# MoE layer, causal ALiBi attention and second MoE layer, macaron style

A Trainium2 kernel in raw Bass, and a series of changes to it. Each change is traced through the code, then its result is given.

The activations `x` of 16 sequences stay in SBUF while `macaron` runs a top-2 mixture-of-experts layer, an attention layer and a second mixture-of-experts layer over them. Each layer is a `nc.Block()` with one instruction stream per engine, and semaphores order the streams. Attention is a pipeline over steps -3 to 16: in one step the engines normalise one sequence, project and split another, take score maxima of a third and exponentiate a fourth, with the middle steps in a hardware loop. The small matrix products of all stages (transposes, projections, output) share one PSUM bank, `side_ps`. The tensor engine counts its fills in `turned`, the draining engine counts its reads in `side_read`, and `use(b, what)` gives the number of each use.

## The inputs

The reference program's inputs, by name, type and shape:

~~~text
L0_attn_x: float32 [16, 512, 128]
L0_attn_Wq: float32 [128, 128]
L0_attn_bq: float32 [128]
L0_attn_Wk: float32 [128, 128]
L0_attn_bk: float32 [128]
L0_attn_Wv: float32 [128, 128]
L0_attn_bv: float32 [128]
L0_attn_Wo: float32 [128, 128]
L0_attn_bo: float32 [128]
L0_ffn_Wr: float32 [8, 128]
L0_ffn_We: float32 [8, 128, 128]
~~~

## The kernel

This version passes the check below. Parts that the changes do not touch are left out, as marked.

~~~python
from contextlib import ExitStack
import numpy as np
import concourse.bass as bass
from concourse import mybir
F32 = mybir.dt.float32
U32 = mybir.dt.uint32
BF16 = mybir.dt.bfloat16
ALU = mybir.AluOpType
ACT = mybir.ActivationFunctionType
AX = mybir.AxisListType
P = 128
NSEQ, S, D = 16, 512, 128
T = S // P
H, HD = 16, 8
E, TOP_K = 8, 2
CAP = int(S * TOP_K / E * 1.5) + 1
EPS = 1e-5
DMA = 16
Q_PARTS = [0, 0, 0, 1, 1, 2]
K_PARTS = [1, 0, 2, 0, 1, 0]
PART_TERMS = [[slice(0, 3), slice(3, 5), slice(5, 6)], [slice(1, 6, 2), slice(0, 5, 4), slice(2, 3)]]
HEAD_ROWS = len(Q_PARTS) * HD
ALIBI_ROW = HEAD_ROWS
FAR_ROW = ALIBI_ROW + 3
SHIFT_ROW = FAR_ROW + 1
FINE_ROW = SHIFT_ROW + 1
FINE = 12
FINES = -(-P // FINE)
SIDE = 64
assert FINE_ROW + FINES == SIDE
PAIRS = H // 2
GROUPS = H // 4
VW = 32
VS = 16
def bf16_parts(a, n):
    parts, rest = [], np.asarray(a, np.float64)
    for _ in range(n):
        bits = rest.astype(np.float32).view(np.uint32)
        bits = (bits + 0x7FFF + ((bits >> 16) & 1)) & np.uint32(0xFFFF0000)
        parts.append((bits >> 16).astype(np.uint16))
        rest = rest - bits.view(np.float32).astype(np.float64)
    return parts
def after(b, n):
    return not isinstance(b, int) or b > n
class Consts:
    def __init__(self, nc, ctx):
# ... lines 47 to 54 left out
        self.placed = ctx.enter_context(nc.semaphore("consts_placed"))
        self.N_PLACED = 2 * DMA
        def place(name, data, dtype):
            src = nc.inline_tensor(np.ascontiguousarray(data), name + "_const")
            dst = ctx.enter_context(nc.sbuf_tensor(name, list(data.shape), dtype))
            src = src.ap() if dtype == F32 else src.ap().bitcast(dtype)
            self.loads.append((dst, src))
            return dst
# ... lines 63 to 93 left out
def moe_layer(nc, tag, x, consts, Wr, We, x_in=None, out=None, ahead=None):
    with ExitStack() as ctx:
        def sb(name, shape, dt=F32):
            return ctx.enter_context(nc.sbuf_tensor(f"{tag}_{name}", shape, dt))
        def ps(name, shape):
            return ctx.enter_context(nc.psum_tensor(f"{tag}_{name}", shape, F32))
        def sem(name):
            return ctx.enter_context(nc.semaphore(f"{tag}_{name}"))
# ... lines 102 to 110 left out
        L = sb("L", [P, T, E])
# ... lines 112 to 124 left out
        HE = E // 2
# ... lines 126 to 146 left out
        RT, GAP, PICKED = 12, 4, 7
# ... lines 148 to 154 left out
        def xt(b, t):
            return x[:, bass.ds((b * T + t) * D, D)]
        def sequence(b):
            return x[:, bass.ds(b * (T * D), T * D)].rearrange("p (t d) -> p t d", d=D)
        def added(b, t, e):
            n = b * T + t
            if isinstance(n, int) and n == 0 and e < 2:
                return e + 1
            if isinstance(n, int) and n == NSEQ * T - 1 and e >= 2:
                return n * HE + e + 1
            return n * HE + (-1, 1, 4, 6)[e]
        def halves_summed(b, t):
            n = b * T + t
            return 1 if isinstance(n, int) and n == 0 else n * 3
        def all_steps(eng, step):
            step(-1, 1, 0, False, True, True)
            step(0, 0, 1, True, True, True)
            with eng.Fori(0, NSEQ // 2 - 2) as i:
                step(2 * i + 1, 1, i + 1, True, True, True)
                step(2 * i + 2, 0, i + 2, True, True, True)
            step(NSEQ - 3, 1, NSEQ // 2 - 1, True, True, True)
            step(NSEQ - 2, 0, NSEQ // 2, True, True, False)
            step(NSEQ - 1, 1, NSEQ // 2, True, False, False)
        @block.sync
        def _(sp):
            if x_in is not None:
                src = x_in.rearrange("b (t p) d -> p (b t) d", p=P)
                def load(b, u):
                    sp.dma_start(sequence(b), src[:, bass.ds(b * T, T), :]).then_inc(x_loaded[u], DMA)
                load(0, 0)
                for dst, c in consts.loads:
# ... lines 186 to 197 left out
            if out is not None:
                dst = out.rearrange("b (t p) d -> p (b t) d", p=P)
                with sp.Fori(0, NSEQ - 1) as b:
                    sp.wait_ge(part_step, b * (3 * T) + (3 * T + 1))
                    sp.dma_start(dst[:, bass.ds(b * T, T), :], sequence(b)).then_inc(stored, DMA)
                sp.wait_ge(part_step, NSEQ * 3 * T)
                sp.dma_start(dst[:, (NSEQ - 1) * T:NSEQ * T, :], sequence(NSEQ - 1)).then_inc(stored, DMA)
                sp.wait_ge(stored, NSEQ * DMA)
        @block.tensor
        def _(pe):
            def turn_h(b, par):
                pe.wait_ge(hn_done, b + 1)
                if after(b, 0):
                    pe.wait_ge(hT_copied, b)
                for t in range(T):
                    mm = nc.tensor.transpose(hT_ps[:, t * P:(t + 1) * P], hn[:, t, :], consts.ident)
                mm.then_inc(hT_out, 1)
            def logits(b, par):
                pe.wait_ge(hT_copied, b + 1)
                if after(b, 0):
                    pe.wait_ge(route_step, b * RT)
                for t in range(T):
                    mm = nc.tensor.matmul(route_ps[:, 0, t, :], hT[par][:, t * P:(t + 1) * P], wrT[:],
                                          start=True, stop=True)
                mm.then_inc(logits_out, 1)
            def places(b):
                pe.wait_ge(route_step, b * RT + PICKED)
                nc.tensor.matmul(route_ps[:, 1, :, :], consts.before_b, picks[:], start=True, stop=False)
                for s in range(1, T):
                    mm = nc.tensor.matmul(route_ps[:, 1, s:T, :], consts.ones_b, picks[:, 0:T - s, :],
                                          start=False, stop=(s == T - 1))
                mm.then_inc(places_out, 1)
            def experts_lo(b, par, t):
                if after(b, 0):
                    pe.wait_ge(acc_step, added(b - 1, t, HE - 1))
                nc.tensor.matmul(lo_ps[t][:], hT[par][:, t * P:(t + 1) * P], we[:, 0:HE, :],
                                 start=True, stop=True).then_inc(lo_out, 1)
            def experts_hi(b, par, t):
                if after(b, 0) or t >= 2:
                    pe.wait_ge(scaled_done, b * T + t - 1)
                nc.tensor.matmul(hi_ps[t % 2][:], hT[par][:, t * P:(t + 1) * P], we[:, HE:E, :],
                                 start=True, stop=True).then_inc(hi_out, 1)
            def step(b, par, half, this, next1, next2):
                if next1:
                    turn_h(b + 1, 1 - par)
                if this:
                    experts_lo(b, par, 0)
                    experts_hi(b, par, 0)
                if next1:
                    logits(b + 1, 1 - par)
                if this:
                    for t in (1, 2):
                        experts_lo(b, par, t)
                        experts_hi(b, par, t)
                    experts_lo(b, par, 3)
                if next1:
                    places(b + 1)
                if this:
                    experts_hi(b, par, 3)
# ... lines 257 to 259 left out
        @block.scalar
        def _(act):
            def normalise(b, par):
                act.wait_ge(nmr_done, b + 1)
                if after(b, 0):
                    act.wait_ge(hT_out, b)
                for t in range(T):
                    ins = nc.scalar.activation(hn[:, t, :], xt(b, t), ACT.Identity,
                                               bias=nmr[:, t:t + 1], scale=rstd[:, t:t + 1])
                ins.then_inc(hn_done, 1)
            def copy_hT(b, par):
                act.wait_ge(hT_out, b + 1)
                if after(b, 1):
                    act.wait_ge(hi_out, (b - 1) * T)
                nc.scalar.activation(hT[par][:], hT_ps[:], ACT.Copy).then_inc(hT_copied, 1)
            def exp_gap(b):
                act.wait_ge(route_step, b * RT + GAP)
                nc.scalar.activation(egap[:], gap[:], ACT.Exp).then_inc(egap_done, 1)
            def scale_products(b, par, t):
                act.wait_ge(hi_out, b * T + t + 1)
                if after(b, 0) or t >= 2:
                    act.wait_ge(part_step, halves_summed(b, t - 2) if t >= 2 else halves_summed(b - 1, t + T - 2))
                if t == 0:
                    act.wait_ge(route_step, b * RT + RT)
                for e in range(HE):
                    ins = nc.scalar.activation(scaled[t % 2][:, e, :], hi_ps[t % 2][:, e, :], ACT.Copy,
                                               scale=gates[par][:, t, HE + e:HE + e + 1])
                ins.then_inc(scaled_done, 1)
            def step(b, par, half, this, next1, next2):
                if next1:
                    copy_hT(b + 1, 1 - par)
                if after(b, 0):
                    scale_products(b - 1, 1 - par, 3)
                if this:
                    scale_products(b, par, 0)
                    scale_products(b, par, 1)
                if next2:
                    normalise(b + 2, par)
                if next1:
                    exp_gap(b + 1)
                if this:
                    scale_products(b, par, 2)
# ... lines 302 to 304 left out
        @block.gpsimd
        def _(pool):
            def take_root(b):
                pool.wait_ge(eps_added, b + 1)
                if after(b, 0):
                    pool.wait_ge(hn_done, b)
                nc.gpsimd.tensor_tensor(rstd[:], veps[:], consts.half_neg, ALU.pow).then_inc(rstd_done, 1)
            def sum_parts(b, t):
                n = b * T + t
                pool.wait_ge(scaled_done, n + 1)
                nc.gpsimd.tensor_tensor(part2[t % 2][:], scaled[t % 2][:, 0:2, :], scaled[t % 2][:, 2:4, :],
                                        ALU.add).then_inc(part_step, 1)
                if t > 0:
                    add_parts(b, t - 1)
                elif after(b, 0):
                    add_parts(b - 1, T - 1)
                pool.wait_ge(part_step, halves_summed(b, t))
                nc.gpsimd.tensor_tensor(part1[t % 2][:], part2[t % 2][:, 0, :], part2[t % 2][:, 1, :],
                                        ALU.add).then_inc(part_step, 1)
            def add_parts(b, t):
                pool.wait_ge(part_step, (b * T + t) * 3 + 2)
                pool.wait_ge(acc_step, added(b, t, HE - 1))
                nc.gpsimd.tensor_tensor(xt(b, t), xt(b, t), part1[t % 2][:], ALU.add).then_inc(part_step, 1)
            def step(b, par, half, this, next1, next2):
                if next2:
                    take_root(b + 2)
                if this:
                    for t in range(T):
                        sum_parts(b, t)
            pool.wait_ge(consts.placed, consts.N_PLACED)
            take_root(0)
            if ahead:
# ... lines 337 to 340 left out
        def _(dve):
            def statistics(b, par, half):
                if x_in is not None:
                    dve.wait_ge(x_loaded[par], half * DMA + DMA)
                if after(b, 0):
                    dve.wait_ge(nmr_done, b)
                for t in range(T):
                    ins = nc.vector.bn_stats(bn[:, t, :], xt(b, t))
                ins.then_inc(bn_done, 1)
            def aggregate(b):
                dve.wait_ge(bn_done, b + 1)
                dve.sem_inc(dve_passed, 1)
                for t in range(T):
                    ins = nc.vector.bn_aggr(mean_var[:, t, :], bn[:, t, :])
                ins.then_inc(stats_done, 1)
            def add_eps(b):
                dve.wait_ge(stats_done, b + 1)
                if after(b, 0):
                    dve.wait_ge(rstd_done, b)
                nc.vector.tensor_scalar(veps[:], mean_var[:, :, 1], EPS, 0.0, ALU.add, ALU.add).then_inc(eps_added, 1)
            def shift_mean(b):
                dve.wait_ge(rstd_done, b + 1)
                nc.vector.scalar_tensor_tensor(out=nmr[:], in0=mean_var[:, :, 0], scalar=-1.0, in1=rstd[:],
                                               op0=ALU.mult, op1=ALU.mult).then_inc(nmr_done, 1)
            def over_e(a):
                return a.to_broadcast([P, T, E])
            number = consts.number.unsqueeze(1).to_broadcast([P, T, E])
            def route(b, par, n):
# ... lines 369 to 392 left out
                elif n == 4:
                    dve.wait_ge(route_step, done + 6)
                    nc.vector.tensor_tensor(picks[:], first[:], second[:], ALU.add).then_inc(route_step, 1)
                elif n == 5:
                    dve.wait_ge(egap_done, b + 1)
                    nc.vector.tensor_scalar(den[:], egap[:], 1.0, 2.0, ALU.add, ALU.mult).then_inc(route_step, 1)
                    nc.vector.tensor_tensor(g2[:], second[:], over_e(egap[:].unsqueeze(2)), ALU.mult).then_inc(
                        route_step, 1)
                elif n == 6:
                    dve.wait_ge(route_step, done + 9)
                    nc.vector.reciprocal(w1[:], den[:])
                    nc.vector.tensor_tensor(g12[:], g2[:], first[:], ALU.add).then_inc(route_step, 1)
                elif n == 7:
                    dve.wait_ge(route_step, done + 10)
# ... lines 407 to 416 left out
            def add_expert(b, par, t, e):
                if e > 0:
                    dve.wait_ge(acc_step, added(b, t, e - 1))
                nc.vector.scalar_tensor_tensor(out=xt(b, t), in0=lo_ps[t][:, e, :],
                                               scalar=gates[par][:, t, e:e + 1], in1=xt(b, t),
                                               op0=ALU.mult, op1=ALU.add).then_inc(acc_step, 1)
            ROUTE_AFTER = {(1, 0): [0], (1, 1): [1], (1, 2): [2], (1, 3): [3], (2, 0): [4], (2, 2): [5],
                           (2, 3): [6], (3, 0): [7], (3, 3): [8]}
            def step(b, par, half, this, next1, next2):
                if next2:
                    statistics(b + 2, par, half)
                for t in range(T):
                    if this:
                        dve.wait_ge(lo_out, b * T + t + 1)
                        if t == 0:
                            dve.wait_ge(route_step, b * RT + RT)
                            dve.wait_ge(hn_done, b + 1)
                    for k in range(HE):
                        if this and k % 2 == 0:
                            add_expert(b, par, t, k // 2)
                        elif this and t > 0:
                            add_expert(b, par, t - 1, 2 + k // 2)
                        elif this and after(b, 0):
                            add_expert(b - 1, 1 - par, T - 1, 2 + k // 2)
                        if next1:
                            for n in ROUTE_AFTER.get((t, k), []):
                                route(b + 1, 1 - par, n)
                        if next2 and (t, k) == (0, 0):
                            aggregate(b + 2)
                        if next2 and (t, k) == (0, 1):
                            add_eps(b + 2)
                        if next2 and (t, k) == (1, 0):
                            shift_mean(b + 2)
# ... lines 450 to 455 left out
            for e in (2, 3):
                add_expert(NSEQ - 1, 1, T - 1, e)
SIDE_WORK = [
    {2: "project_q", 4: "shift_hi", 8: "project_k"},
    {1: "turn_o1", 6: "project_v"},
    {1: "turn_o", 6: "shift_lo", 10: "output"},
    {1: "turn_o0", 8: "turn_h"},
]
PREPARE = {(0, 5): "split_q0", (0, 6): "split_q1", (0, 7): "split_q2", (0, 8): "split_q3",
           (0, 10): "split_k0", (1, 0): "split_k1", (1, 1): "split_k2", (1, 2): "split_k3", (2, 5): "add_bias"}
NORMALISE = {(2, 0): "statistics", (2, 1): "aggregate", (2, 2): "add_eps", (2, 3): "take_root", (2, 7): "shift_mean",
             (2, 8): "normalise0", (2, 9): "normalise1", (2, 10): "normalise2", (3, 0): "normalise3"}
PV_AFTER = {3: 0, 5: 1, 7: 2, 9: 3}
MAX_UNITS = 11
EXP_UNITS = 10
MASK_UNITS = 4
def max_unit(n):
    return [(3, [0]), (3, [1]), (3, [2]), (3, [3]), (2, [0]), (2, [1]), (2, [2]), (2, [3]),
            (1, [0, 1]), (1, [2, 3]), (0, [0, 1, 2, 3])][n]
def exp_unit(n):
    if n < 4:
        return [(n, 0, 0)]
    if n < 8:
        return [(n - 4, 1, 0), (n - 4, 3, 3 * P)]
    return [(2 * (n - 8), 2, 0), (2 * (n - 8) + 1, 2, 2 * P)]
class AttentionOperands:
    def __init__(self, nc, ctx, consts, Wq, bq, Wk, bk, Wv, bv, Wo, bo):
        def sb(name, shape, dt=F32):
            return ctx.enter_context(nc.sbuf_tensor(f"att_{name}", shape, dt))
# ... lines 485 to 493 left out
        self.weights_in = ctx.enter_context(nc.semaphore("att_weights_in"))
        self.rows_in = ctx.enter_context(nc.semaphore("att_rows_in"))
        self.v_set = ctx.enter_context(nc.semaphore("att_v_set"))
        self.N_WEIGHTS, self.N_ROWS, self.N_V = 8 * DMA, 8 * DMA, 6
    def load(self, eng):
# ... lines 499 to 505 left out
        for i in range(2):
            for ab in range(2):
                r = ab * SIDE
                eng.dma_start(self.q_st[i][r + ALIBI_ROW:r + SIDE], self.consts.q_rows).then_inc(self.rows_in, DMA)
                eng.dma_start(self.k_st[i][r + ALIBI_ROW:r + SIDE], self.consts.k_rows[ab]).then_inc(self.rows_in, DMA)
    def set_v(self, pool):
        for i in range(2):
            self.nc.gpsimd.memset(self.v[i][:], 0.0).then_inc(self.v_set, 1)
        pool.wait_ge(self.v_set, 2)
        for i in range(2):
            for ab in range(2):
                one = ab * VS + HD
                self.nc.gpsimd.memset(self.v[i][:, :, :, ab, one:one + 1], 1.0).then_inc(self.v_set, 1)
def attention(nc, x, consts, ops):
    scratch = nc.dram_tensor("qk_parts", [2, 2, len(Q_PARTS), 2, HD, PAIRS, S], BF16, kind="Internal").ap()
    w, q_st, k_st, v = ops.w, ops.q_st, ops.k_st, ops.v
    bq_col, bk_col, bv_col, bo_rows = ops.bq_col, ops.bk_col, ops.bv_col, ops.bo_rows
    with ExitStack() as ctx:
        def sb(name, shape, dt=F32):
            return ctx.enter_context(nc.sbuf_tensor(f"att_{name}", shape, dt))
        def ps(name, shape):
            return ctx.enter_context(nc.psum_tensor(f"att_{name}", shape, F32))
        def sem(name):
            return ctx.enter_context(nc.semaphore(f"att_{name}"))
        def both(f):
            return [f(0), f(1)]
# ... lines 532 to 535 left out
        hn = sb("hn", [P, T, D])
        hT = both(lambda i: sb(f"hT{i}", [P, S]))
        qk = both(lambda i: sb(f"qk{i}", [P, S]))
        rest = both(lambda i: sb(f"rest{i}", [P, S]))
        parts = both(lambda i: sb(f"parts{i}", [P, 3, S], BF16))
        neg_max = both(lambda i: sb(f"neg_max{i}", [P, 2, 2, PAIRS // 2, T], BF16))
        shift = sb("shift", [T * H // 2, P], BF16)
        probs = both(lambda i: sb(f"probs{i}", [P, EXP_UNITS, S]))
        oT = sb("oT", [P, S])
        rden = sb("rden", [P, T, PAIRS])
        bv_cols = sb("bv_cols", [P, P])
        out_bias = sb("out_bias", [P, D])
        o = sb("o", [P, T, D])
        o_fm = sb("o_fm", [P, S])
        RING = 3
        max_ps = [ps(f"max{i}", [P, S]) for i in range(RING)]
        exp_ps = [ps(f"exp{i}", [P, S]) for i in range(RING)]
        pv_ps = ps("pv", [P, S])
        side_ps = ps("side", [P, S])
        bias_scaled = sem("bias_scaled")
        bv_spread, bias_out, bias_ready = sem("bv_spread"), sem("bias_out"), sem("bias_ready")
        pool_passed, dve_passed = sem("pool_passed"), sem("dve_passed")
        bn_done, stats_done, eps_added = sem("bn_done"), sem("stats_done"), sem("eps_added")
        rstd_done = sem("rstd_done")
        nmr_done = sem("nmr_done")
        hn_done = sem("hn_done")
        bias_added = sem("bias_added")
        split_step = both(lambda s: sem(f"split_step{s}"))
        scratch_in = both(lambda i: both(lambda s: sem(f"scratch_in{i}{s}")))
        stack_in = both(lambda i: both(lambda hf: sem(f"stack_in{i}{hf}")))
        shift_in = both(lambda i: both(lambda hf: sem(f"shift_in{i}{hf}")))
        SCRATCH_DMAS = 3
        STACK_DMAS = 5
        SHIFT_DMAS = 1
        max_out = sem("max_out")
        max_read = sem("max_read")
        exp_out = sem("exp_out")
        exp_done = sem("exp_done")
        masked = sem("masked")
        pv_out = sem("pv_out")
        pv_read = sem("pv_read")
        turned = sem("turned")
        side_read = sem("side_read")
        rden_done = sem("rden_done")
        NM, NE, NK = GROUPS * MAX_UNITS, GROUPS * EXP_UNITS, GROUPS * MASK_UNITS
        HALVES = GROUPS // 2
        order = [what for g in SIDE_WORK for what in g.values()]
        def present(b, what):
            if not isinstance(b, int):
                return True
            offset = {"turn_h": 3, "project_q": 2, "project_k": 2, "project_v": 1, "shift_lo": 1, "shift_hi": 0,
                      "turn_o1": -1, "turn_o": -1, "output": -1, "turn_o0": 0}[what]
            return 0 <= b + offset < NSEQ
        L = len(order)
        before = {-3: 0}
        for n in range(-2, NSEQ + 2):
            before[n] = before[n - 1] + sum(present(n - 1, what) for what in order)
        def use(b, what):
            here = order[:order.index(what) + 1]
            if isinstance(b, int):
                return before[b] + sum(present(b, w) for w in here)
            return b * L + (before[2] - 2 * L + len(here))
        block = ctx.enter_context(nc.Block())
        def xt(b, t):
            return x[:, bass.ds((b * T + t) * D, D)]
        def sequence(b):
            return x[:, bass.ds(b * (T * D), T * D)].rearrange("p (t d) -> p t d", d=D)
        def all_steps(eng, step):
            for b in range(-3, 2):
                step(b, b % 2, b // 2)
            with eng.Fori(1, NSEQ // 2 - 2) as i:
                step(2 * i, 0, i)
                step(2 * i + 1, 1, i)
            for b in range(NSEQ - 4, NSEQ + 1):
                step(b, b % 2, b // 2)
        def there(b):
            return not isinstance(b, int) or 0 <= b < NSEQ
        def walk(b, par, half, on_max=None, on_exp=None, on_pv=None, on_side=None, on_prepare=None):
            for g in range(GROUPS):
                for n in range(MAX_UNITS):
                    if on_max and there(b + 1):
                        on_max(b + 1, 1 - par, half + par, g, n)
                    if on_exp and n < EXP_UNITS and there(b):
                        on_exp(b, par, half, g, n)
                    if on_prepare and (g, n) in PREPARE and there(b + 2):
                        on_prepare(b + 2, par, half + 1, PREPARE[g, n])
                    if on_prepare and (g, n) in NORMALISE and there(b + 3):
                        on_prepare(b + 3, 1 - par, half + par + 1, NORMALISE[g, n])
                    if on_side and n in SIDE_WORK[g] and present(b, SIDE_WORK[g][n]):
                        on_side(b, par, half, SIDE_WORK[g][n])
                    if on_pv and n in PV_AFTER:
                        if g > 0 and there(b):
                            on_pv(b, par, g - 1, PV_AFTER[n])
                        if g == 0 and there(b - 1):
                            on_pv(b - 1, 1 - par, GROUPS - 1, PV_AFTER[n])
        def dve_splits(b, which):
            return isinstance(b, int) and b == 0 and which == "k"
        def split(eng, ops_of, passed, b, par, half, what):
            s, n = int(what[-2] == "k"), int(what[-1])
            if n == 0:
                eng.wait_ge(side_read, use(b - 2, "project_k" if s else "project_q"))
                if after(b, 0):
                    eng.wait_ge(scratch_in[1 - par][s], (half + par) * (SCRATCH_DMAS * DMA))
                eng.sem_inc(passed, 1)
# ... lines 640 to 652 left out
        def _(sp):
            def store_parts(b, par, half, side):
                for part, terms in enumerate(PART_TERMS[side]):
                    sp.wait_ge(split_step[side], b * 4 + (1, 3, 4)[part])
                    dst = scratch[par, side, terms].rearrange("t u d r s -> (u d r) t s")
                    sp.dma_start(dst, parts[side][:, part].unsqueeze(1).to_broadcast(list(dst.shape))).then_inc(
                        scratch_in[par][side], DMA)
# ... lines 660 to 671 left out
            def place_shift(b, par, half, hf):
                sp.wait_ge(side_read, use(b if hf else b - 1, "shift_hi" if hf else "shift_lo"))
                pairs = slice(hf * PAIRS // 2, (hf + 1) * PAIRS // 2)
                sp.dma_start(q_st[par][SHIFT_ROW:SHIFT_ROW + SIDE + 1:SIDE, pairs, :],
                             shift[:]).then_inc(shift_in[par][hf], DMA)
            def step(b, par, half):
                if there(b):
                    place_shift(b, par, half, 1)
                if there(b + 2):
                    store_parts(b + 2, par, half + 1, 0)
                    store_parts(b + 2, par, half + 1, 1)
                    stack(b + 2, par, half + 1, 0)
                if there(b + 1):
                    place_shift(b + 1, 1 - par, half, 0)
                if there(b + 2):
                    stack(b + 2, par, half + 1, 1)
            all_steps(sp, step)
        @block.tensor
        def _(pe):
# ... lines 691 to 728 left out
            def weigh_values(b, par, g, j):
                half_at, ab = divmod(g, 2)
                if j == 0:
# ... lines 732 to 734 left out
                    if g == 0:
                        pe.wait_ge(side_read, use(b - 1, "project_v"))
                for hh in range(4):
                    n, c = next((n, c) for n in range(EXP_UNITS) for h, jj, c in exp_unit(n) if (h, jj) == (hh, j))
                    mm = nc.tensor.matmul(pv_ps[VW * hh:VW * (hh + 1), j * P:S], v[par][:, j, 4 * half_at + hh, ab, :],
                                          probs[g % 2][:, n, c:c + S - j * P], start=(ab == 0 and j == 0),
                                          stop=(ab == 1 and j == T - 1))
                if j == T - 1:
                    mm.then_inc(pv_out, 1)
            def side(b, par, half, what):
                n = use(b, what)
                if not isinstance(n, int) or n > 1:
                    pe.wait_ge(side_read, n - 1)
                if what == "turn_h":
                    pe.wait_ge(hn_done, (b + 3) * T + T)
                    for t in range(T):
                        mm = nc.tensor.transpose(side_ps[:, t * P:(t + 1) * P], hn[:, t, :], consts.ident)
                elif what in ("project_q", "project_k"):
                    mm = nc.tensor.matmul(side_ps[:], w["wq" if what == "project_q" else "wk"][:], hT[par][:],
                                          start=True, stop=True)
                elif what == "project_v":
                    for t in range(T):
                        mm = nc.tensor.matmul(side_ps[:, t * P:(t + 1) * P], hT[1 - par][:, t * P:(t + 1) * P],
                                              w["wv"][:], start=True, stop=True)
                elif what in ("shift_lo", "shift_hi"):
                    hi = what == "shift_hi"
                    pe.wait_ge(max_read, (b if hi else b + 1) * NM + (NM if hi else NM // 2))
                    mm = nc.tensor.transpose(side_ps[0:T * H // 2, 0:P // 2].bitcast(BF16),
                                             neg_max[par if hi else 1 - par][:, int(hi)], consts.ident_b)
                elif what == "turn_o":
                    pe.wait_ge(side_read, use(b, "turn_o1"))
                    for t in range(T):
                        mm = nc.tensor.transpose(side_ps[:, t * P:(t + 1) * P], o[:, t, :], consts.ident)
                elif what == "output":
                    for t in range(T):
                        mm = nc.tensor.matmul(side_ps[:, t * P:(t + 1) * P], o_fm[:, t * P:(t + 1) * P],
                                              w["wo"][:], start=True, stop=True)
                else:
                    hf = int(what[-1])
                    pe.wait_ge(pv_read, (b - 1 if hf else b) * HALVES + (hf + 1))
                    for t in range(T):
                        mm = nc.tensor.transpose(side_ps[:, t * P:(t + 1) * P], oT[:, t * P:(t + 1) * P], consts.ident)
                mm.then_inc(turned, 1)
            def step(b, par, half):
                walk(b, par, half, take_max_scores, take_exp_scores, weigh_values, side)
# ... lines 780 to 782 left out
            pe.wait_ge(bv_spread, 1)
            nc.tensor.matmul(side_ps[:, 0:D], bv_cols[:], w["wo"][:], start=True, stop=True).then_inc(bias_out, 1)
            pe.wait_ge(bias_ready, 1)
            all_steps(pe, step)
        @block.scalar
        def _(act):
            def exponentiate(b, par, half, g, n):
                m = g * EXP_UNITS + n
                act.wait_ge(exp_out, b * NE + (m + 1))
                if n == 0:
                    if g >= 2:
                        act.wait_ge(pv_out, b * GROUPS + (g - 1))
                    elif after(b, 0):
                        act.wait_ge(pv_out, (b - 1) * GROUPS + (g + 3))
                nc.scalar.activation(probs[g % 2][:, n, :], exp_ps[m % RING][:], ACT.Exp).then_inc(exp_done, 1)
            def copy_values(b, par, g, j):
                if j < T - 1 or g % 2 == 0:
                    return
                hf = g // 2
                act.wait_ge(pv_out, b * GROUPS + (g + 1))
                if hf == 1:
                    act.wait_ge(turned, use(b, "turn_o0"))
                elif after(b, 0):
                    act.wait_ge(turned, use(b, "turn_o1"))
                nc.scalar.activation(oT[:], pv_ps[:], ACT.Copy).then_inc(pv_read, 1)
            def side(b, par, half, what):
                if what in ("project_v", "output", "turn_o0", "turn_o1"):
                    return
                act.wait_ge(turned, use(b, what))
                if what == "turn_h":
                    nc.scalar.activation(hT[1 - par][:], side_ps[:], ACT.Copy).then_inc(side_read, 1)
                elif what in ("project_q", "project_k"):
                    s = int(what == "project_k")
                    if after(b, -2):
                        act.wait_ge(split_step[s], (b + 1) * 4 + 4)
                    nc.scalar.activation(qk[s][:], side_ps[:], ACT.Identity,
                                         bias=(bk_col if s else bq_scaled)[:],
                                         scale=1.0 if s else HD ** -0.5).then_inc(side_read, 1)
                elif what in ("shift_lo", "shift_hi"):
                    hi = what == "shift_hi"
                    if hi:
                        act.wait_ge(shift_in[par][0], (half + 1) * (SHIFT_DMAS * DMA))
                    elif after(b, -1):
                        act.wait_ge(shift_in[par][1], (half + 1) * (SHIFT_DMAS * DMA))
                    nc.scalar.activation(shift[:], side_ps[0:T * H // 2, 0:P // 2].bitcast(BF16),
                                         ACT.Copy).then_inc(side_read, 1)
                elif what == "turn_o":
                    nc.scalar.activation(o_fm[:], side_ps[:], ACT.Copy).then_inc(side_read, 1)
            def normalise(b, par, half, what):
                if what[:-1] != "normalise":
                    return
                t = int(what[-1])
                if t == 0:
                    act.wait_ge(nmr_done, b + 1)
                    if after(b, 0):
                        act.wait_ge(turned, use(b - 4, "turn_h"))
                nc.scalar.activation(hn[:, t, :], xt(b, t), ACT.Identity,
                                     bias=nmr[:, t:t + 1], scale=rstd[:, t:t + 1]).then_inc(hn_done, 1)
            def step(b, par, half):
                walk(b, par, half, None, exponentiate, copy_values, side, normalise)
            act.wait_ge(ops.weights_in, ops.N_WEIGHTS)
            nc.scalar.activation(bq_scaled[:], bq_col[:], ACT.Copy, scale=HD ** -0.5).then_inc(bias_scaled, 1)
            act.wait_ge(bias_scaled, 1)
            all_steps(act, step)
        @block.gpsimd
        def _(pool):
            def mask(b, par, half, g, n):
                if n not in (3, 7, EXP_UNITS - 1):
                    return
                pool.wait_ge(exp_done, b * NE + (g * EXP_UNITS + n + 1))
                pool.sem_inc(pool_passed, 1)
                group = probs[g % 2][:].rearrange("p n (a c) -> p n a c", c=P)
                if n == EXP_UNITS - 1:
# ... lines 856 to 861 left out
            def prepare(b, par, half, what):
                if what[:-2] == "split_":
                    if not dve_splits(b, what[-2]):
                        split(pool, nc.gpsimd, pool_passed, b, par, half, what)
                elif what == "take_root":
                    pool.wait_ge(eps_added, b + 1)
                    if after(b, 0):
                        pool.wait_ge(hn_done, b * T)
                    nc.gpsimd.tensor_tensor(rstd[:], veps[:], consts.half_neg, ALU.pow).then_inc(rstd_done, 1)
                elif what == "add_bias":
                    pool.wait_ge(hn_done, b * T + T)
                    seq = sequence(b)
                    if not after(b, 0):
                        pool.wait_ge(bias_ready, 1)
                    nc.gpsimd.tensor_tensor(seq, seq, out_bias[:].unsqueeze(1).to_broadcast([P, T, D]),
                                            ALU.add).then_inc(bias_added, 1)
            def step(b, par, half):
                walk(b, par, half, on_exp=mask, on_prepare=prepare)
            pool.wait_ge(ops.weights_in, ops.N_WEIGHTS)
            all_steps(pool, step)
        @block.vector
        def _(dve):
            def find_max(b, par, half, g, n):
                i, heads = max_unit(n)
                m = g * MAX_UNITS + n
                dve.wait_ge(max_out, b * NM + (m + 1))
                width = (i + 1) * P
                nc.vector.tensor_reduce(neg_max[par][:, g // 2, 1 - g % 2, heads[0]:heads[0] + len(heads), i],
                                        max_ps[m % RING][:, 0:len(heads) * width].rearrange("p (r k) -> p r k", k=width),
                                        AX.X, ALU.max, negate=True).then_inc(max_read, 1)
            def statistics(b, par, half, what):
                if what[:-2] == "split_" and dve_splits(b, what[-2]):
                    split(dve, nc.vector, dve_passed, b, par, half, what)
                elif what == "statistics":
# ... lines 896 to 904 left out
                        ins = nc.vector.bn_aggr(mean_var[:, t, :], bn[:, t, :])
                    ins.then_inc(stats_done, 1)
                elif what == "add_eps":
                    dve.wait_ge(stats_done, b + 1)
                    if after(b, 0):
                        dve.wait_ge(rstd_done, b)
                    nc.vector.tensor_scalar(veps[:], mean_var[:, :, 1], EPS, 0.0, ALU.add, ALU.add).then_inc(eps_added, 1)
                elif what == "shift_mean":
                    dve.wait_ge(rstd_done, b + 1)
                    nc.vector.scalar_tensor_tensor(out=nmr[:], in0=mean_var[:, :, 0], scalar=-1.0, in1=rstd[:],
                                                   op0=ALU.mult, op1=ALU.mult).then_inc(nmr_done, 1)
            def side(b, par, half, what):
                if what == "project_v":
                    dve.wait_ge(turned, use(b, what))
                    if after(b, 0):
                        dve.wait_ge(pv_out, b * GROUPS)
                    nc.vector.tensor_copy(
                        v[1 - par][:].rearrange("p t r s c -> p t r (s c)").rearrange(
                            "p t r (k c) -> p t r k c", c=VS)[:, :, :, 0:4:3, 0:HD],
                        side_ps[:].rearrange("p (t r s c) -> p t r s c", t=T, s=2, c=HD)).then_inc(side_read, 1)
                elif what == "output":
                    dve.wait_ge(turned, use(b, what))
                    dve.wait_ge(bias_added, b)
                    seq = sequence(b - 1)
                    nc.vector.tensor_tensor(seq, side_ps[:].rearrange("p (t d) -> p t d", d=D), seq,
                                            ALU.add).then_inc(side_read, 1)
                elif what in ("turn_o0", "turn_o1"):
                    hf = int(what[-1])
                    c = b - 1 if hf else b
                    dve.wait_ge(turned, use(b, what))
                    heads = side_ps[:].rearrange("p (t h c) -> p t h c", t=T, c=VS)
                    nc.vector.reciprocal(rden[:].unsqueeze(3), heads[:, :, :, HD:HD + 1]).then_inc(rden_done, 1)
                    dve.wait_ge(rden_done, c * HALVES + (hf + 1))
                    nc.vector.tensor_tensor(o[:, :, hf * PAIRS * HD:(hf + 1) * PAIRS * HD].rearrange("p t (h c) -> p t h c", c=HD),
                                            heads[:, :, :, 0:HD], rden[:].unsqueeze(3).to_broadcast([P, T, PAIRS, HD]),
                                            ALU.mult).then_inc(side_read, 1)
            def step(b, par, half):
                walk(b, par, half, find_max, None, None, side, statistics)
            dve.wait_ge(ops.weights_in, ops.N_WEIGHTS)
            dve.wait_ge(ops.v_set, ops.N_V)
            nc.vector.tensor_copy(bv_cols[:], bv_col[:].to_broadcast([P, P])).then_inc(bv_spread, 1)
            dve.wait_ge(bias_out, 1)
            nc.vector.tensor_tensor(out_bias[:], side_ps[:, 0:D], bo_rows[:], ALU.add).then_inc(bias_ready, 1)
            all_steps(dve, step)
def macaron(nc, x_in, Wq, bq, Wk, bk, Wv, bv, Wo, bo, Wr, We, out):
    with ExitStack() as ctx:
        x = ctx.enter_context(nc.sbuf_tensor("x", [P, NSEQ * T * D], F32))
        consts = Consts(nc, ctx)
        ops = AttentionOperands(nc, ctx, consts, Wq, bq, Wk, bk, Wv, bv, Wo, bo)
        moe_layer(nc, "moe1", x, consts, Wr, We, x_in=x_in, ahead=ops)
        attention(nc, x, consts, ops)
        moe_layer(nc, "moe2", x, consts, Wr, We, out=out)
_INS = ["L0_attn_x", "L0_attn_Wq", "L0_attn_bq", "L0_attn_Wk", "L0_attn_bk", "L0_attn_Wv", "L0_attn_bv",
        "L0_attn_Wo", "L0_attn_bo", "L0_ffn_Wr", "L0_ffn_We"]
def kernel(**inputs):
# ... lines 960 to 967 left out
    args = [nc.dram_tensor(n, list(a.shape), mybir.dt.from_np(a.dtype), kind="ExternalInput").ap()
            for n, a in arrays.items()]
    args.append(nc.dram_tensor("out", [NSEQ, S, D], F32, kind="ExternalOutput").ap())
# ... lines 971 to 974 left out
~~~

## The check

Each version is built for the chip and then run in the instruction-level simulator with its race detector on. The run must end, and the outputs must be finite and agree with the reference within bounds. A version can fail by a data race (a PSUM bank conflict among them), a semaphore race, a deadlock, NaN or inf, wrong values, a read of memory that it has not written, or a refusal by the build. The simulator fills memory that was never written with NaN and refuses most reads of bytes that still belong to an earlier tile.

## Change 1, to the kernel above

~~~diff
--- before.py
+++ after.py
@@ -465,6 +465,7 @@
            (0, 10): "split_k0", (1, 0): "split_k1", (1, 1): "split_k2", (1, 2): "split_k3", (2, 5): "add_bias"}
 NORMALISE = {(2, 0): "statistics", (2, 1): "aggregate", (2, 2): "add_eps", (2, 3): "take_root", (2, 7): "shift_mean",
              (2, 8): "normalise0", (2, 9): "normalise1", (2, 10): "normalise2", (3, 0): "normalise3"}
+FINISH = {(3, 3): "add_output"}
 PV_AFTER = {3: 0, 5: 1, 7: 2, 9: 3}
 MAX_UNITS = 11
 EXP_UNITS = 10
@@ -547,6 +548,7 @@
         out_bias = sb("out_bias", [P, D])
         o = sb("o", [P, T, D])
         o_fm = sb("o_fm", [P, S])
+        y = sb("y", [P, T, D])
         RING = 3
         max_ps = [ps(f"max{i}", [P, S]) for i in range(RING)]
         exp_ps = [ps(f"exp{i}", [P, S]) for i in range(RING)]
@@ -560,6 +562,7 @@
         nmr_done = sem("nmr_done")
         hn_done = sem("hn_done")
         bias_added = sem("bias_added")
+        y_added = sem("y_added")
         split_step = both(lambda s: sem(f"split_step{s}"))
         scratch_in = both(lambda i: both(lambda s: sem(f"scratch_in{i}{s}")))
         stack_in = both(lambda i: both(lambda hf: sem(f"stack_in{i}{hf}")))
@@ -619,6 +622,8 @@
                         on_exp(b, par, half, g, n)
                     if on_prepare and (g, n) in PREPARE and there(b + 2):
                         on_prepare(b + 2, par, half + 1, PREPARE[g, n])
+                    if on_prepare and (g, n) in FINISH and there(b - 1):
+                        on_prepare(b - 1, 1 - par, half + par - 1, FINISH[g, n])
                     if on_prepare and (g, n) in NORMALISE and there(b + 3):
                         on_prepare(b + 3, 1 - par, half + par + 1, NORMALISE[g, n])
                     if on_side and n in SIDE_WORK[g] and present(b, SIDE_WORK[g][n]):
@@ -806,10 +811,23 @@
                     act.wait_ge(turned, use(b, "turn_o1"))
                 nc.scalar.activation(oT[:], pv_ps[:], ACT.Copy).then_inc(pv_read, 1)
             def side(b, par, half, what):
-                if what in ("project_v", "output", "turn_o0", "turn_o1"):
+                if what in ("turn_o0", "turn_o1"):
                     return
                 act.wait_ge(turned, use(b, what))
-                if what == "turn_h":
+                if what == "project_v":
+                    if after(b, 0):
+                        act.wait_ge(pv_out, b * GROUPS)
+                    nc.scalar.activation(
+                        v[1 - par][:].rearrange("p t r s c -> p t r (s c)").rearrange(
+                            "p t r (k c) -> p t r k c", c=VS)[:, :, :, 0:4:3, 0:HD],
+                        side_ps[:].rearrange("p (t r s c) -> p t r s c", t=T, s=2, c=HD),
+                        ACT.Copy).then_inc(side_read, 1)
+                elif what == "output":
+                    if after(b, 1):
+                        act.wait_ge(y_added, b - 1)
+                    nc.scalar.activation(y[:], side_ps[:].rearrange("p (t d) -> p t d", d=D),
+                                         ACT.Copy).then_inc(side_read, 1)
+                elif what == "turn_h":
                     nc.scalar.activation(hT[1 - par][:], side_ps[:], ACT.Copy).then_inc(side_read, 1)
                 elif what in ("project_q", "project_k"):
                     s = int(what == "project_k")
@@ -875,6 +893,11 @@
                         pool.wait_ge(bias_ready, 1)
                     nc.gpsimd.tensor_tensor(seq, seq, out_bias[:].unsqueeze(1).to_broadcast([P, T, D]),
                                             ALU.add).then_inc(bias_added, 1)
+                elif what == "add_output":
+                    pool.wait_ge(side_read, use(b + 1, "output"))
+                    pool.wait_ge(bias_added, b + 1)
+                    seq = sequence(b)
+                    nc.gpsimd.tensor_tensor(seq, seq, y[:], ALU.add).then_inc(y_added, 1)
             def step(b, par, half):
                 walk(b, par, half, on_exp=mask, on_prepare=prepare)
             pool.wait_ge(ops.weights_in, ops.N_WEIGHTS)
@@ -914,21 +937,7 @@
                     nc.vector.scalar_tensor_tensor(out=nmr[:], in0=mean_var[:, :, 0], scalar=-1.0, in1=rstd[:],
                                                    op0=ALU.mult, op1=ALU.mult).then_inc(nmr_done, 1)
             def side(b, par, half, what):
-                if what == "project_v":
-                    dve.wait_ge(turned, use(b, what))
-                    if after(b, 0):
-                        dve.wait_ge(pv_out, b * GROUPS)
-                    nc.vector.tensor_copy(
-                        v[1 - par][:].rearrange("p t r s c -> p t r (s c)").rearrange(
-                            "p t r (k c) -> p t r k c", c=VS)[:, :, :, 0:4:3, 0:HD],
-                        side_ps[:].rearrange("p (t r s c) -> p t r s c", t=T, s=2, c=HD)).then_inc(side_read, 1)
-                elif what == "output":
-                    dve.wait_ge(turned, use(b, what))
-                    dve.wait_ge(bias_added, b)
-                    seq = sequence(b - 1)
-                    nc.vector.tensor_tensor(seq, side_ps[:].rearrange("p (t d) -> p t d", d=D), seq,
-                                            ALU.add).then_inc(side_read, 1)
-                elif what in ("turn_o0", "turn_o1"):
+                if what in ("turn_o0", "turn_o1"):
                     hf = int(what[-1])
                     c = b - 1 if hf else b
                     dve.wait_ge(turned, use(b, what))
~~~

The change moves the `project_v` and `output` drains of `side_ps` from the vector engine to the scalar engine, the latter through a new buffer `y` that gpsimd adds into `x` in `add_output`. Two things are to be checked: whether the `v` memsets counted by `v_set` are ordered before the scalar engine's first write of `v`, and whether `side_read` and `y_added` order every write and read of `y`.

`set_v` issues two zero memsets and four memsets of 1.0, six increments of `v_set`, and `N_V` is 6. The vector engine runs `dve.wait_ge(ops.v_set, ops.N_V)` before the `tensor_copy` that increments `bv_spread`. The tensor engine waits for `bv_spread` before `all_steps(pe, step)`, whose `side` increments `turned`. The scalar engine first writes `v` at step -1, behind a wait for `turned` at 7, so all six memsets are complete. Step 0 writes the other buffer, which has no earlier reader. From step 1 on, the writes wait for `pv_out` at `b * GROUPS`, when all four groups of the buffer's earlier sequence have read it.

`output` runs at steps 1 to 16, and `add_output` runs at (3, 3) of the same sixteen steps. The tensor engine waits for `n - 1` before use `n`, so `side_read` reaches `use(b + 1, "output")` only when that copy into `y` is complete; gpsimd reads `y` behind it. At step `b` the scalar engine overwrites `y` behind `y_added` at `b - 1`, the adds of sequences 0 to `b - 2`. Step 1 has no earlier reader. Every access to `y` is ordered.

Verdict: it passes the check.

Result: the version passed the check.

## Change 2, on top of change 1

~~~diff
--- before.py
+++ after.py
@@ -937,7 +937,21 @@
                     nc.vector.scalar_tensor_tensor(out=nmr[:], in0=mean_var[:, :, 0], scalar=-1.0, in1=rstd[:],
                                                    op0=ALU.mult, op1=ALU.mult).then_inc(nmr_done, 1)
             def side(b, par, half, what):
-                if what in ("turn_o0", "turn_o1"):
+                if what == "project_v":
+                    dve.wait_ge(turned, use(b, what))
+                    if after(b, 0):
+                        dve.wait_ge(pv_out, b * GROUPS)
+                    nc.vector.tensor_copy(
+                        v[1 - par][:].rearrange("p t r s c -> p t r (s c)").rearrange(
+                            "p t r (k c) -> p t r k c", c=VS)[:, :, :, 0:4:3, 0:HD],
+                        side_ps[:].rearrange("p (t r s c) -> p t r s c", t=T, s=2, c=HD)).then_inc(side_read, 1)
+                elif what == "output":
+                    dve.wait_ge(turned, use(b, what))
+                    dve.wait_ge(bias_added, b)
+                    seq = sequence(b - 1)
+                    nc.vector.tensor_tensor(seq, side_ps[:].rearrange("p (t d) -> p t d", d=D), seq,
+                                            ALU.add).then_inc(side_read, 1)
+                elif what in ("turn_o0", "turn_o1"):
                     hf = int(what[-1])
                     c = b - 1 if hf else b
                     dve.wait_ge(turned, use(b, what))
~~~

The change gives the vector engine's `side` branches for `project_v` and `output` again, while the scalar engine's branches and gpsimd's `add_output` stay. Two things are to be checked: whether `side_read` advances exactly once for each use of `side_ps` that `use` counts, and whether each sequence's output projection is added into `x` exactly once, with its accesses to `x` ordered.

`project_v` first occurs at step -1, where `use` gives 4 + 3 = 7. Both engines wait for `turned` at 7, read `side_ps`, write the same elements of `v[1 - par]` and increment `side_read`. `after(b, 0)` is false there, so neither branch has another wait, and neither engine waits for the other.

`side_ps` is `[P, S]` in fp32: 2048 bytes, one whole bank on all 128 partitions. The PSUM page of the Trainium skill says that two engines on one bank and quadrant collide, reads against reads included, and that the hardware does not arbitrate. The two reads are unordered, which is a data race. `side_read` also rises by two for one use, so the tensor engine's wait for 7 before `shift_lo` passes after a single drain.

The first `output` is at step 1. The vector engine adds `side_ps` into `sequence(b - 1)`, and gpsimd adds the copy in `y` again, so each projection is added twice. That second fault lies two steps behind the collision.

Verdict: it fails with a data race.

Result: the version failed with a data race.

~~~text
PsumBankConflict: PSUM bank conflict (core 0): Activation READ(att_side) and the earlier DVE READ(att_side) both use PSUM bank 7, partitions 0-31, and nothing orders them: the earlier instruction is DVE instruction #765 and engine Activation is only synchronized with DVE instructions through #761. Two engines may not access one 2048-byte PSUM bank within the same 32-partition quadrant at the same time, reads included and whether or not their bytes overlap (here partitions 0-127 on DVE and 0-127 on Activation): the bank is one single-ported RAM per partition and the hardware does not arbitrate. On trn2 the NEFF runs to completion and NRT reports TRAINIUM_NC_ERROR_TYPE_PSUM_COLLISION (NRT_EXEC_COMPLETED_WITH_ERR, code 1004), a colliding read can return corrupted data and a colliding Activation or DVE write is mostly dropped; measured for every pairing of a PE write, an Activation read or write and a DVE read or write in one block, clean across quadrants and across banks. Order the two with a semaphore wait, or put them on different banks. (neuron-cc's scheduler fences such pairs, in a pass concourse does not run; Tile serializes the accesses to each PSUM bank.)
[cut]
~~~

## Change 3, on top of change 1

~~~diff
--- before.py
+++ after.py
@@ -751,7 +751,7 @@
                 if not isinstance(n, int) or n > 1:
                     pe.wait_ge(side_read, n - 1)
                 if what == "turn_h":
-                    pe.wait_ge(hn_done, (b + 3) * T + T)
+                    pe.wait_ge(hn_done, (b + 2) * T + T)
                     for t in range(T):
                         mm = nc.tensor.transpose(side_ps[:, t * P:(t + 1) * P], hn[:, t, :], consts.ident)
                 elif what in ("project_q", "project_k"):
@@ -811,24 +811,11 @@
                     act.wait_ge(turned, use(b, "turn_o1"))
                 nc.scalar.activation(oT[:], pv_ps[:], ACT.Copy).then_inc(pv_read, 1)
             def side(b, par, half, what):
-                if what in ("turn_o0", "turn_o1"):
+                if what in ("project_v", "output", "turn_o0", "turn_o1"):
                     return
                 act.wait_ge(turned, use(b, what))
-                if what == "project_v":
-                    if after(b, 0):
-                        act.wait_ge(pv_out, b * GROUPS)
-                    nc.scalar.activation(
-                        v[1 - par][:].rearrange("p t r s c -> p t r (s c)").rearrange(
-                            "p t r (k c) -> p t r k c", c=VS)[:, :, :, 0:4:3, 0:HD],
-                        side_ps[:].rearrange("p (t r s c) -> p t r s c", t=T, s=2, c=HD),
-                        ACT.Copy).then_inc(side_read, 1)
-                elif what == "output":
-                    if after(b, 1):
-                        act.wait_ge(y_added, b - 1)
-                    nc.scalar.activation(y[:], side_ps[:].rearrange("p (t d) -> p t d", d=D),
-                                         ACT.Copy).then_inc(side_read, 1)
-                elif what == "turn_h":
-                    nc.scalar.activation(hT[1 - par][:], side_ps[:], ACT.Copy).then_inc(side_read, 1)
+                if what == "turn_h":
+                    nc.scalar.activation(hT[par][:], side_ps[:], ACT.Copy).then_inc(side_read, 1)
                 elif what in ("project_q", "project_k"):
                     s = int(what == "project_k")
                     if after(b, -2):
@@ -853,7 +840,7 @@
                 if t == 0:
                     act.wait_ge(nmr_done, b + 1)
                     if after(b, 0):
-                        act.wait_ge(turned, use(b - 4, "turn_h"))
+                        act.wait_ge(turned, use(b - 3, "turn_h"))
                 nc.scalar.activation(hn[:, t, :], xt(b, t), ACT.Identity,
                                      bias=nmr[:, t:t + 1], scale=rstd[:, t:t + 1]).then_inc(hn_done, 1)
             def step(b, par, half):
~~~

The change drops the scalar engine's `project_v` and `output` branches, makes `turn_h` write `hT[par]`, and shifts by one the `turn_h` wait on `hn_done` and the `normalise` wait on `turned`. Two things are to be checked: whether those shifted waits let each `hn` be written before it is transposed and transposed before it is overwritten, and whether `side_read` advances for every `project_v` and `output`.

At step -3 the tensor engine's only work is `turn_h`. Its new wait, `(b + 2) * T + T`, is -4 + 4 = 0, which holds before any write of `hn`. The use number is 1, so the wait on `side_read` is skipped, and the transposes read `hn` once `bias_ready` is 1. The scalar engine's `normalise` of sequence 0 also belongs to step -3. It waits for `nmr_done` at 1; `after(0, 0)` is false, so the wait on `turned` is skipped.

Nothing orders the tensor engine's read of `hn[:, 0, :]` and the scalar engine's write of it, so this is a data race on `hn`. For a later sequence s, `normalise` does wait for `turn_h` at step s - 3, but that transpose waits for only 4s writes and takes sequence s - 1.

For `project_v` and `output` the scalar engine now returns, and the vector engine's `side` handles only `turn_o0` and `turn_o1`. `side_read` would stop at 6, before `project_v`, use 7 at step -1. `hT[par]` is also not the buffer that the next step's `project_q` and `project_k` read. Both faults lie behind the race at use 1.

Verdict: it fails with a data race.

Result: the version failed with a data race.

~~~text
RaceCondition: Single-core race (core 0)
WRITE(att_hn) without proper synchronization with prior op READ(att_hn) which is PE instruction #322, but this WRITE is only synchronized with PE instructions through #321.
Prior Instruction I-2197 :  PE Matmult wait:S[att_hn_done]>=0 out=[dt.float32@att_side_set:[[512, 128], [1, 128]]] in=[dt.float32@f32_consts_set:[[140, 128], [1, 128]], dt.float32@att_hn_set:[[512, 128], [1, 128]]] start_tensor_calc=True stop_tensor_calc=True is_transpose=True tile_size=(128, 128) tile_position=(0, 0) 
Current Instruction I-5697 : ACT Activation wait:S[att_nmr_done]>=1 out=[dt.float32@att_hn_set:[[512, 128], [1, 128]]] in=[dt.float32@x_set:[[8192, 128], [1, 128]], dt.float32@att_nmr_set:[[4, 128], [1, 1]], dt.float32@att_rstd_set:[[4, 128], [1, 1]], 0] func=ActivationFunctionType.Identity  update:S[att_hn_done]++1
~~~
